# Four-layer residual recurrent stack (conditioned GRU, hash-routed expert layer, gated leaky recurrence, tanh RNN) as one hand-synchronised raw Bass kernel

A Trainium2 kernel in raw Bass, reviewed for correctness before it was run.

## The reference

~~~python
import numpy as np
import jax
import jax.numpy as jnp
def _softmax(x, axis=-1):
    return jax.nn.softmax(x, axis=axis)
def _gelu(x):
    return jax.nn.gelu(x, approximate=True)
def _silu(x):
    return jax.nn.silu(x)
def _sigmoid(x):
    return jax.nn.sigmoid(x)
def _layernorm(x, axis=-1, eps=1e-05):
    m = jnp.mean(x, axis=axis, keepdims=True)
    v = jnp.var(x, axis=axis, keepdims=True)
    return (x - m) / jnp.sqrt(v + eps)
def _scatter_add(tgt, idx, src, axis=0):
    return tgt.at[idx].add(src)
def _segment_sum(src, seg, n):
    return jax.ops.segment_sum(src, seg, n)
kernel_name = 'mk_cond_resid_d4_seqx_r4_b38c88'
def setup_inputs(seed: int=0):
    np.random.seed(seed)
    _w = jnp.asarray
    def _rec_inputs():
        import jax
        import jax.numpy as jnp
        _rk = jax.random.key(seed)
        x = 4.136e-05 + 0.9999 * jax.random.normal(jax.random.fold_in(_rk, 1), (128, 64, 256), jnp.float32)
        _lenS = 64 - jax.random.randint(jax.random.fold_in(_rk, 7), (128,), 0, max(1, 64 // 4) + 1, jnp.int32)
        _lenS2 = 64 - jax.random.randint(jax.random.fold_in(_rk, 8), (128,), 0, max(1, 64 // 4) + 1, jnp.int32)
        cond_1024 = -0.00608245 + 1.00131 * jax.random.normal(jax.random.fold_in(_rk, 11), (128, 256), jnp.float32)
        itok_BxS_2_50255 = jax.random.randint(jax.random.fold_in(_rk, 12), (128, 64), 2, 12564, jnp.int32)
        return (x, cond_1024, itok_BxS_2_50255)
    x, cond_1024, itok_BxS_2_50255 = _rec_inputs()
    def _L0_cond_setup():
        import jax, jax.numpy as jnp
        import numpy as np
        B, T, D_IN, V_IN, E = (64, 128, 256, 256, 256)
        key = jax.random.key(seed)
        ks = jax.random.split(key, 16)
        s = 0.01
        return {'video': jax.random.normal(ks[0], (B, V_IN), jnp.float32), 'seq': jax.random.normal(ks[1], (B, T, D_IN), jnp.float32), 'W_z': jax.random.normal(ks[2], (D_IN, E), jnp.float32) * s, 'U_z': jax.random.normal(ks[3], (E, E), jnp.float32) * s, 'C_z': jax.random.normal(ks[4], (V_IN, E), jnp.float32) * s, 'b_z': jnp.zeros((E,), jnp.float32), 'W_r': jax.random.normal(ks[5], (D_IN, E), jnp.float32) * s, 'U_r': jax.random.normal(ks[6], (E, E), jnp.float32) * s, 'C_r': jax.random.normal(ks[7], (V_IN, E), jnp.float32) * s, 'b_r': jnp.zeros((E,), jnp.float32), 'W': jax.random.normal(ks[8], (D_IN, E), jnp.float32) * s, 'U': jax.random.normal(ks[9], (E, E), jnp.float32) * s, 'C': jax.random.normal(ks[10], (V_IN, E), jnp.float32) * s, 'b': jnp.zeros((E,), jnp.float32)}
    _L0_cond_all = _L0_cond_setup()
    _L0_cond_in = {k: v for k, v in _L0_cond_all.items() if k in ('W_z', 'U_z', 'C_z', 'b_z', 'W_r', 'U_r', 'C_r', 'b_r', 'W', 'U', 'C', 'b')}
    del _L0_cond_all
    def _L1_cond_setup():
        import jax, jax.numpy as jnp
        import numpy as np
        HASH_PRIME = 5099
        MIN_CAPACITY = 4
        key = jax.random.key(seed)
        ks = jax.random.split(key, 8)
        B, T, D, F, E = (8, 512, 256, 512, 16)
        return {'x': jax.random.normal(ks[0], (B, T, D), dtype=jnp.float32), 'token_ids': jax.random.randint(ks[1], (B, T), 0, 50257, dtype=jnp.int32), 'shift_state': jax.random.normal(ks[2], (B, D), dtype=jnp.float32), 'time_maa_k': jax.random.uniform(ks[3], (D,), dtype=jnp.float32), 'time_maa_r': jax.random.uniform(ks[4], (D,), dtype=jnp.float32), 'w_recept': jax.random.normal(ks[5], (D, D), dtype=jnp.float32) * 0.02, 'w_key': jax.random.normal(ks[6], (E, D, F), dtype=jnp.float32) * 0.02, 'w_value': jax.random.normal(ks[7], (E, F, D), dtype=jnp.float32) * 0.02}
    _L1_cond_all = _L1_cond_setup()
    _L1_cond_in = {k: v for k, v in _L1_cond_all.items() if k in ('time_maa_k', 'time_maa_r', 'w_recept', 'w_key', 'w_value')}
    del _L1_cond_all
    def _L2_cond_setup():
        import jax, jax.numpy as jnp
        import numpy as np
        LATENT = 256
        key = jax.random.key(seed)
        k1, k2, k3, k4 = jax.random.split(key, 4)
        B, T, D = (64, 128, LATENT)
        h_t = jax.random.normal(k1, (B, D), dtype=jnp.float32)
        z = jax.random.normal(k2, (B, T, D), dtype=jnp.float32)
        bound = 1.0 / np.sqrt(2 * D)
        W = jax.random.uniform(k3, (D, 2 * D), minval=-bound, maxval=bound, dtype=jnp.float32)
        b = jax.random.uniform(k4, (D,), minval=-bound, maxval=bound, dtype=jnp.float32)
        alpha = jnp.full((D,), 0.1, dtype=jnp.float32)
        return {'h_t': h_t, 'z': z, 'W': W, 'b': b, 'alpha': alpha}
    _L2_cond_all = _L2_cond_setup()
    _L2_cond_in = {k: v for k, v in _L2_cond_all.items() if k in ('W', 'b', 'alpha')}
    del _L2_cond_all
    def _L3_cond_setup():
        import jax, jax.numpy as jnp
        import numpy as np
        import math
        N, T, D, H = (128, 128, 256, 256)
        key = jax.random.key(seed)
        k1, k2, k3, k4 = jax.random.split(key, 4)
        x = jax.random.normal(k1, (N, T, D), dtype=jnp.float32)
        h0 = jax.random.normal(k2, (N, H), dtype=jnp.float32)
        Wx = jax.random.normal(k3, (D, H), dtype=jnp.float32) / math.sqrt(D)
        Wh = jax.random.normal(k4, (H, H), dtype=jnp.float32) / math.sqrt(H)
        b = jnp.zeros((H,), dtype=jnp.float32)
        return {'x': x, 'h0': h0, 'Wx': Wx, 'Wh': Wh, 'b': b}
    _L3_cond_all = _L3_cond_setup()
    _L3_cond_in = {k: v for k, v in _L3_cond_all.items() if k in ('Wx', 'Wh', 'b')}
    del _L3_cond_all
    return {'x': x, 'cond_1024': cond_1024, 'itok_BxS_2_50255': itok_BxS_2_50255, 'L0_cond_W_z': _L0_cond_in['W_z'], 'L0_cond_U_z': _L0_cond_in['U_z'], 'L0_cond_C_z': _L0_cond_in['C_z'], 'L0_cond_b_z': _L0_cond_in['b_z'], 'L0_cond_W_r': _L0_cond_in['W_r'], 'L0_cond_U_r': _L0_cond_in['U_r'], 'L0_cond_C_r': _L0_cond_in['C_r'], 'L0_cond_b_r': _L0_cond_in['b_r'], 'L0_cond_W': _L0_cond_in['W'], 'L0_cond_U': _L0_cond_in['U'], 'L0_cond_C': _L0_cond_in['C'], 'L0_cond_b': _L0_cond_in['b'], 'L1_cond_time_maa_k': _L1_cond_in['time_maa_k'], 'L1_cond_time_maa_r': _L1_cond_in['time_maa_r'], 'L1_cond_w_recept': _L1_cond_in['w_recept'], 'L1_cond_w_key': _L1_cond_in['w_key'], 'L1_cond_w_value': _L1_cond_in['w_value'], 'L2_cond_W': _L2_cond_in['W'], 'L2_cond_b': _L2_cond_in['b'], 'L2_cond_alpha': _L2_cond_in['alpha'], 'L3_cond_Wx': _L3_cond_in['Wx'], 'L3_cond_Wh': _L3_cond_in['Wh'], 'L3_cond_b': _L3_cond_in['b']}
def reference(x, cond_1024, itok_BxS_2_50255, L0_cond_W_z, L0_cond_U_z, L0_cond_C_z, L0_cond_b_z, L0_cond_W_r, L0_cond_U_r, L0_cond_C_r, L0_cond_b_r, L0_cond_W, L0_cond_U, L0_cond_C, L0_cond_b, L1_cond_time_maa_k, L1_cond_time_maa_r, L1_cond_w_recept, L1_cond_w_key, L1_cond_w_value, L2_cond_W, L2_cond_b, L2_cond_alpha, L3_cond_Wx, L3_cond_Wh, L3_cond_b):
    import jax
    import jax.numpy as jnp
    def _L0_cond_ref(video, seq, W_z, U_z, C_z, b_z, W_r, U_r, C_r, b_r, W, U, C, b):
        import jax, jax.numpy as jnp
        import numpy as np
        B, T, D_IN, V_IN, E = (64, 128, 256, 256, 256)
        vz = video @ C_z + b_z
        vr = video @ C_r + b_r
        vh = video @ C + b
        xz = jnp.einsum('btd,de->bte', seq, W_z)
        xr = jnp.einsum('btd,de->bte', seq, W_r)
        xh = jnp.einsum('btd,de->bte', seq, W)
        def step(h, xs):
            xzt, xrt, xht = xs
            z = jax.nn.sigmoid(xzt + h @ U_z + vz)
            r = jax.nn.sigmoid(xrt + h @ U_r + vr)
            hh = jnp.tanh(xht + r * h @ U + vh)
            h_new = (1.0 - z) * h + z * hh
            return (h_new, h_new)
        h0 = jnp.zeros((seq.shape[0], U.shape[0]), seq.dtype)
        xs = (jnp.swapaxes(xz, 0, 1), jnp.swapaxes(xr, 0, 1), jnp.swapaxes(xh, 0, 1))
        _, out_t = jax.lax.scan(step, h0, xs)
        return jnp.swapaxes(out_t, 0, 1)
    def _L1_cond_ref(x, token_ids, shift_state, time_maa_k, time_maa_r, w_recept, w_key, w_value):
        import jax, jax.numpy as jnp
        import numpy as np
        HASH_PRIME = 5099
        MIN_CAPACITY = 4
        B, T, D = x.shape
        E = w_key.shape[0]
        N = B * T
        C = max(MIN_CAPACITY, N // E)
        xprev = jnp.concatenate([shift_state[:, None, :], x[:, :-1]], axis=1)
        dxprev = xprev - x
        xk = x + dxprev * time_maa_k
        xr = x + dxprev * time_maa_r
        e_idx = token_ids.reshape(N).astype(jnp.int32) * HASH_PRIME % E
        onehot = (e_idx[:, None] == jnp.arange(E, dtype=jnp.int32)[None, :]).astype(jnp.int32)
        pos = jnp.take_along_axis(jnp.cumsum(onehot, axis=0), e_idx[:, None], axis=1)[:, 0] - 1
        keep = pos < C
        slot = jnp.where(keep, e_idx * C + pos, E * C)
        xk_flat = xk.reshape(N, D)
        buf = jnp.zeros((E * C + 1, D), dtype=x.dtype).at[slot].set(xk_flat)
        expert_in = buf[:E * C].reshape(E, C, D)
        h = jnp.square(jax.nn.relu(jnp.einsum('ecd,edf->ecf', expert_in, w_key)))
        expert_out = jnp.einsum('ecf,efd->ecd', h, w_value)
        out_pad = jnp.concatenate([expert_out.reshape(E * C, D), jnp.zeros((1, D), dtype=x.dtype)], axis=0)
        y = out_pad[slot].reshape(B, T, D)
        r = jax.nn.sigmoid(jnp.einsum('btd,ed->bte', xr, w_recept))
        return r * y
    def _L2_cond_ref(h_t, z, W, b, alpha):
        import jax, jax.numpy as jnp
        import numpy as np
        LATENT = 256
        D = h_t.shape[-1]
        Wh = W[:, :D]
        Wz = W[:, D:]
        leak = 1.0 - alpha
        def step(h, z_t):
            gate = jax.nn.sigmoid(h @ Wh.T + z_t @ Wz.T + b)
            h_new = jnp.tanh(h * leak + gate * z_t)
            return (h_new, h_new)
        _, hs = jax.lax.scan(step, h_t, jnp.swapaxes(z, 0, 1))
        return jnp.swapaxes(hs, 0, 1)
    def _L3_cond_ref(x, h0, Wx, Wh, b):
        import jax, jax.numpy as jnp
        import numpy as np
        import math
        N, T, D, H = (128, 128, 256, 256)
        xW = jnp.einsum('ntd,dh->nth', x, Wx) + b
        def step(h_prev, xw_t):
            h_next = jnp.tanh(h_prev @ Wh + xw_t)
            return (h_next, h_next)
        _, hs = jax.lax.scan(step, h0, jnp.swapaxes(xW, 0, 1))
        return jnp.swapaxes(hs, 0, 1)
    x = x + _L0_cond_ref(cond_1024, x, L0_cond_W_z, L0_cond_U_z, L0_cond_C_z, L0_cond_b_z, L0_cond_W_r, L0_cond_U_r, L0_cond_C_r, L0_cond_b_r, L0_cond_W, L0_cond_U, L0_cond_C, L0_cond_b)
    x = x + _L1_cond_ref(x, itok_BxS_2_50255, cond_1024, L1_cond_time_maa_k, L1_cond_time_maa_r, L1_cond_w_recept, L1_cond_w_key, L1_cond_w_value)
    x = x + _L2_cond_ref(cond_1024, x, L2_cond_W, L2_cond_b, L2_cond_alpha)
    x = x + _L3_cond_ref(x, cond_1024, L3_cond_Wx, L3_cond_Wh, L3_cond_b)
    return x
_drawn_inputs = setup_inputs
def setup_inputs(seed=0):
    import zlib
    import numpy as np
    out = dict(_drawn_inputs(seed))
    spreads = {'L0_cond_b_z': (0.0, 0.8),
     'L0_cond_b_r': (0.0, 2.0),
     'L0_cond_b': (0.0, 0.1),
     'L2_cond_alpha': (0.10000000149011612, 0.6),
     'L3_cond_b': (0.0, 2.0)}
    factors = {'L0_cond_W_z': 5.86,
     'L0_cond_U_z': 32.864,
     'L0_cond_C_z': 8.0,
     'L0_cond_W_r': 64.0,
     'L0_cond_U_r': 64.0,
     'L0_cond_C_r': 64.0,
     'L1_cond_time_maa_k': 5.515,
     'L1_cond_time_maa_r': 8.0,
     'L1_cond_w_recept': 8.0,
     'L1_cond_w_key': 3.051,
     'L1_cond_w_value': 2.776,
     'L2_cond_b': 200.0,
     'L0_cond_U': 5.153,
     'L3_cond_Wh': 4.893}
    for name, (base, spread) in spreads.items():
        noise = np.random.default_rng([zlib.crc32(name.encode()), seed]).standard_normal(out[name].shape)
        drawn = base * np.exp(spread * noise) if base else spread * noise
        out[name] = jnp.asarray(drawn.astype(out[name].dtype))
    for name, factor in factors.items():
        out[name] = (out[name] * factor).astype(out[name].dtype)
    return out
~~~

## The kernel

A first version; none has passed the check yet.

The kernel keeps the whole activation sequence resident in SBUF, transposed so that features sit on partitions and batch on the free axis, and updates it in place layer by layer. Layer 0 overlaps the next step's input projections with the current recurrent step, while receptance and expert dispatch trail one step behind. Expert rows are scattered to DRAM by computed slot, run through double-buffered expert weights, and gathered back while layers 2 and 3 run as a skewed pipeline. All ordering between the five engines uses monotonic semaphores whose wait values are computed from the step index.

~~~python
import numpy as np
from contextlib import ExitStack
import concourse.bass as bass
import concourse.mybir as mybir
F32 = mybir.dt.float32
I32 = mybir.dt.int32
U32 = mybir.dt.uint32
ALU = mybir.AluOpType
ACT = mybir.ActivationFunctionType
AX = mybir.AxisListType
P = 128
B, T, D = 128, 64, 256
K = D // P
W = K * B
E, F = 16, 512
C = B * T // E
FT = F // P
ST = C // P
NSLOT = E * C
HASH = 5099 % E
NVEC = 8
V_BZ, V_BR, V_BH, V_MK, V_MR, V_B2, V_AL, V_B3 = range(NVEC)
(W_Z, W_R, W_H, U_Z, U_R, U_H, C_Z, C_R, C_H, W_REC, L2_H, L2_Z, L3_X, L3_H) = range(14)
NW = 14
def build(nc, x, cond, ids, mats, vecs, w_key, w_value, out, rows, yrows):
    with ExitStack() as ctx:
        def sb(name, shape, dt=F32):
            return ctx.enter_context(nc.sbuf_tensor(name, shape, dt))
        def sem(name):
            return ctx.enter_context(nc.semaphore(name))
        bank = [ctx.enter_context(nc.psum_tensor(f"bank{i}", [P, 512], F32)) for i in range(8)]
        xs = sb("xs", [P, (T + 1) * W])
        rr = sb("rr", [P, T * W])
        wm = sb("wm", [P, NW, K, D])
        vec = sb("vec", [P, NVEC, K])
        ident = sb("ident", [P, P])
        vr, vz, vc = (sb(n, [P, W]) for n in ("vr", "vz", "vc"))
        leak_t, b2_t = sb("leak_t", [P, W]), sb("b2_t", [P, W])
        leak = sb("leak", [P, K])
        h = sb("h", [P, 2, W])
        rg, zg, hh = sb("rg", [P, W]), sb("zg", [P, W]), sb("hh", [P, W])
        rh, wh, ph = sb("rh", [P, W]), sb("wh", [P, W]), sb("ph", [P, W])
        dx = sb("dx", [P, 2, W])
        mixed = sb("mixed", [P, 2, W])
        xk, xr = mixed[:, 0, :], mixed[:, 1, :]
        row = sb("row", [P, 2, D])
        slot_i = sb("slot_i", [P, T], I32)
        idx = sb("idx", [P, 2], I32)
        wk = sb("wk", [P, 2, K, F])
        wv = sb("wv", [P, 2, FT, D])
        ein = sb("ein", [P, 2, ST, D])
        einT = sb("einT", [P, K, C])
        hid = wm[:, 0:4, :, :].rearrange("p m k d -> p (m k d)").rearrange("p (f c) -> p f c", f=FT)
        yo = wm[:, 4:8, :, :].rearrange("p m k d -> p (m k d)").rearrange("p (u s d) -> p u s d", u=2, s=ST)
        hrel = wm[:, 8:10, :, :].rearrange("p m k d -> p (m k d)").rearrange("p (u c) -> p u c", u=2)
        ET = E * T
        onehot = rr[:, 0:ET].rearrange("p (e t) -> p e t", t=T)
        onehot_f = rr[:, 0:ET]
        eidx = rr[:, ET:2 * ET].rearrange("p (e t) -> p e t", t=T)
        carry = rr[:, 2 * ET:3 * ET]
        count = rr[:, 3 * ET:4 * ET]
        count3 = count.rearrange("p (e t) -> p e t", t=T)
        total = rr[:, 4 * ET:4 * ET + E]
        before = rr[:, 4 * ET + E:4 * ET + 2 * E]
        lower = rr[:, 4 * ET + 64:4 * ET + 64 + P]
        ef = rr[:, 5 * ET:5 * ET + T]
        pos = rr[:, 5 * ET + T:5 * ET + 2 * T]
        keep = rr[:, 5 * ET + 2 * T:5 * ET + 3 * T]
        slot_f = rr[:, 5 * ET + 3 * T:5 * ET + 4 * T]
        id_i = sb("id_i", [P, T], I32)
        zeros = sb("zeros", [P, W])
        x_in = sem("x_in")
        w_in = sem("w_in")
        c_in = sem("c_in")
        id_in = sem("id_in")
        zfill = sem("zfill")
        zeros_set = sem("zeros_set")
        consts = sem("consts")
        const_step = sem("const_step")
        route_step = sem("route_step")
        total_ready = sem("total_ready")
        before_mm = sem("before_mm")
        slots_ready = sem("slots_ready")
        v_mm = sem("v_mm")
        v_ready = sem("v_ready")
        h_ready = sem("h_ready")
        r_proj, z_proj, c_proj = sem("r_proj"), sem("z_proj"), sem("c_proj")
        rv_ready, zv_ready, cv_ready = sem("rv_ready"), sem("zv_ready"), sem("cv_ready")
        r_mm, z_mm, c_mm = sem("r_mm"), sem("z_mm"), sem("c_mm")
        r_sig, z_sig, c_tanh = sem("r_sig"), sem("z_sig"), sem("c_tanh")
        rh_ready, wh_ready, ph_ready = sem("rh_ready"), sem("wh_ready"), sem("ph_ready")
        x1_ready, dx_ready = sem("x1_ready"), sem("dx_ready")
        xk_ready, xr_ready = sem("xk_ready"), sem("xr_ready")
        rec_mm, rec_sig = sem("rec_mm"), sem("rec_sig")
        tr_mm, row_ready = sem("tr_mm"), sem("row_ready")
        idx_ready = sem("idx_ready")
        scat = [sem("scat0"), sem("scat1")]
        ex_in = [sem("ex_in0"), sem("ex_in1")]
        einT_mm, einT_ready = sem("einT_mm"), sem("einT_ready")
        h_mm, rel_ready, hid_ready = sem("h_mm"), sem("rel_ready"), sem("hid_ready")
        o_mm, o_ready = sem("o_mm"), sem("o_ready")
        y_out = [sem("y_out0"), sem("y_out1")]
        idy_ready = sem("idy_ready")
        gath = [sem("gath0"), sem("gath1")]
        yT_mm, ry_ready, x2_ready = sem("yT_mm"), sem("ry_ready"), sem("x2_ready")
        h2_ready, h3_ready = sem("h2_ready"), sem("h3_ready")
        hl_ready = sem("hl_ready")
        g_proj, gb_ready, g_mm, g_sig = sem("g_proj"), sem("gb_ready"), sem("g_mm"), sem("g_sig")
        gz_ready, pre_ready = sem("gz_ready"), sem("pre_ready")
        x3_ready, p3_mm, out_ready = sem("x3_ready"), sem("p3_mm"), sem("out_ready")
        stored = sem("stored")
        h2, h3 = h, mixed
        g2 = rg
        gz, pre, hl = rh, ph, wh
        ZROWS = 512
        N_ZFILL = NSLOT // ZROWS
        def at(t, k=None):
            return bass.ds(t * W, W) if k is None else bass.ds(t * W + k * B, B)
        def half(k):
            return slice(k * B, (k + 1) * B)
        block = ctx.enter_context(nc.Block())
        @block.sync
        def _(sp):
            sp.dma_start(id_i[:, :], ids).then_inc(id_in, 16)
            sp.dma_start(xs[:, 0:W], cond).then_inc(c_in, 16)
            sp.dma_start(vec[:, :, :], vecs).then_inc(c_in, 16)
            with sp.Fori(0, T // 2) as n:
                sp.wait_ge(x_in, n * 16)
                sp.dma_start(xs[:, bass.ds((2 * n + 1) * W, 2 * W)], x[:, bass.ds(n * 2 * W, 2 * W)]).then_inc(x_in, 16)
            sp.wait_ge(scat[0], 16 * (T // 2))
            sp.wait_ge(scat[1], 16 * (T // 2))
            def load(e, u):
                sp.dma_start(ein[:, u, :, :],
                             rows[bass.ds(e * C, C), :].rearrange("(s p) d -> p s d", p=P)).then_inc(ex_in[u], 16)
                sp.dma_start(wk[:, u, :, :], w_key[:, bass.ds(e * K * F, K * F)]
                             .rearrange("p (k f) -> p k f", k=K)).then_inc(ex_in[u], 16)
                sp.dma_start(wv[:, u, :, :], w_value[:, bass.ds(e * FT * D, FT * D)]
                             .rearrange("p (f d) -> p f d", f=FT)).then_inc(ex_in[u], 16)
            def store(e, u):
                sp.wait_ge(o_ready, (e + 1) * ST)
                sp.dma_start(yrows[bass.ds(e * C, C), :].rearrange("(s p) d -> p s d", p=P),
                             yo[:, u, :, :]).then_inc(y_out[u], 16)
            for e in range(2):
                load(e, e)
            with sp.Fori(1, E // 2) as n:
                for u in range(2):
                    sp.wait_ge(o_mm, (2 * n + u - 1) * ST)
                    load(2 * n + u, u)
                    store(2 * n + u - 2, u)
            for e in range(E - 2, E):
                store(e, e % 2)
            with sp.Fori(0, T // 2) as n:
                sp.wait_ge(out_ready, 2 * n + 2)
                sp.dma_start(out[:, bass.ds(n * 2 * W, 2 * W)], xs[:, bass.ds((2 * n + 1) * W, 2 * W)]).then_inc(stored, 16)
            sp.wait_ge(stored, 16 * (T // 2))
        @block.tensor
        def _(pe):
            R, Z, H = bank[0:2], bank[2:4], bank[4:6]
            REC, TR = bank[6], bank[7]
            def prod(dst, m, rhs, start, stop):
                for o in range(K):
                    for k in range(K):
                        mm = pe.matmul(dst[:, half(o)], wm[:, m, k, o * P:(o + 1) * P], rhs(k),
                                       start=start and o == 0 and k == 0,
                                       stop=stop and k == K - 1, skip_group_check=True)
                return mm
            pe.wait_ge(c_in, 32)
            pe.wait_ge(w_in, 16)
            for i, (m, dst) in enumerate(((C_R, R[0]), (C_Z, Z[0]), (C_H, H[0]))):
                prod(dst, m, lambda k: xs[:, half(k)], True, True).then_inc(v_mm, 1)
            pe.wait_ge(total_ready, 1)
            pe.matmul(REC[:, 0:E], lower, total, start=True, stop=True).then_inc(before_mm, 1)
            def x_at(t):
                return lambda k: xs[:, at(t + 1, k)]
            def receptance(t, first=False):
                pe.wait_ge(xr_ready, t + 1)
                if not first:
                    pe.wait_ge(rec_sig, t)
                prod(REC, W_REC, lambda k: xr[:, half(k)], True, True).then_inc(rec_mm, 1)
            def turn_rows(t, first=False):
                pe.wait_ge(xk_ready, t + 1)
                if not first:
                    pe.wait_ge(row_ready, t)
                for k in range(K):
                    mm = pe.transpose(TR[:, k * P:(k + 1) * P], xk[:, half(k)], ident[:, :])
                mm.then_inc(tr_mm, 1)
            def step(t, u, first=False, last=False):
                hp = lambda k: h[:, u, half(k)]
                pe.wait_ge(h_ready, t + 1)
                pe.wait_ge(rv_ready, t + 1)
                prod(R[u], U_R, hp, False, True).then_inc(r_mm, 1)
                pe.wait_ge(zv_ready, t + 1)
                prod(Z[u], U_Z, hp, False, True).then_inc(z_mm, 1)
                if not last:
                    pe.wait_ge(x_in, (t + 2 + (u == 0)) * 8)
                    prod(R[1 - u], W_R, x_at(t + 1), True, False).then_inc(r_proj, 1)
                pe.wait_ge(cv_ready, t + 1)
                pe.wait_ge(rh_ready, t + 1)
                prod(H[u], U_H, lambda k: rh[:, half(k)], False, True).then_inc(c_mm, 1)
                if not last:
                    prod(Z[1 - u], W_Z, x_at(t + 1), True, False).then_inc(z_proj, 1)
                    prod(H[1 - u], W_H, x_at(t + 1), True, False).then_inc(c_proj, 1)
                if not first:
                    receptance(t - 1, first=isinstance(t, int) and t == 1)
                    turn_rows(t - 1, first=isinstance(t, int) and t == 1)
            pe.wait_ge(x_in, 16)
            pe.wait_ge(v_ready, 3)
            prod(R[0], W_R, x_at(0), True, False).then_inc(r_proj, 1)
            prod(Z[0], W_Z, x_at(0), True, False).then_inc(z_proj, 1)
            prod(H[0], W_H, x_at(0), True, False).then_inc(c_proj, 1)
            step(0, 0, first=True)
            step(1, 1)
            with pe.Fori(1, T // 2 - 1) as n:
                step(2 * n, 0)
                step(2 * n + 1, 1)
            step(T - 2, 0)
            step(T - 1, 1, last=True)
            receptance(T - 1)
            turn_rows(T - 1)
            TT, HB, OB = bank[0:2], bank[2:4], bank[4:6]
            def turn_in(e, u, n, first=False):
                pe.wait_ge(ex_in[u], (n + 1) * 48)
                if not first:
                    pe.wait_ge(einT_ready, e * K)
                for k in range(K):
                    for s in range(ST):
                        mm = pe.transpose(TT[k][:, s * P:(s + 1) * P], ein[:, u, s, k * P:(k + 1) * P], ident[:, :])
                    mm.then_inc(einT_mm, 1)
            def hidden(e, u, first=False):
                pe.wait_ge(einT_ready, (e + 1) * K)
                for f in range(FT):
                    if not (first and f < 2):
                        pe.wait_ge(rel_ready, e * FT + f - 1)
                    for k in range(K):
                        mm = pe.matmul(HB[f % 2][:, :], wk[:, u, k, f * P:(f + 1) * P], einT[:, k, :],
                                       start=k == 0, stop=k == K - 1)
                    mm.then_inc(h_mm, 1)
            def project(e, u, first=False):
                pe.wait_ge(hid_ready, (e + 1) * FT)
                for s in range(ST):
                    if not (first and s < 2):
                        pe.wait_ge(o_ready, e * ST + s - 1)
                    for f in range(FT):
                        mm = pe.matmul(OB[s % 2][:, 0:D], hid[:, f, s * P:(s + 1) * P], wv[:, u, f, :],
                                       start=f == 0, stop=f == FT - 1)
                    mm.then_inc(o_mm, 1)
            turn_in(0, 0, 0, first=True)
            hidden(0, 0, first=True)
            turn_in(1, 1, 0)
            project(0, 0, first=True)
            hidden(1, 1)
            turn_in(2, 0, 1)
            project(1, 1)
            with pe.Fori(1, E // 2 - 1) as n:
                hidden(2 * n, 0)
                turn_in(2 * n + 1, 1, n)
                project(2 * n, 0)
                hidden(2 * n + 1, 1)
                turn_in(2 * n + 2, 0, n + 1)
                project(2 * n + 1, 1)
            hidden(E - 2, 0)
            turn_in(E - 1, 1, E // 2 - 1)
            project(E - 2, 0)
            hidden(E - 1, 1)
            project(E - 1, 1)
            G, Q, Y = bank[0:2], bank[2:4], bank[6:8]
            def turn_y(t, u, m, first=False):
                pe.wait_ge(gath[u], (m + 1) * 16)
                if not first:
                    pe.wait_ge(ry_ready, t - 1)
                for k in range(K):
                    mm = pe.transpose(Y[u][:, k * B:(k + 1) * B], row[:, u, k * P:(k + 1) * P], ident[:, :])
                mm.then_inc(yT_mm, 1)
            def proj2(t, u):
                pe.wait_ge(x2_ready, t + 1)
                prod(G[u], L2_Z, x_at(t), True, False).then_inc(g_proj, 1)
            def l3(t, u, first=False):
                pe.wait_ge(x3_ready, t + 1)
                prod(Q[u], L3_X, x_at(t), True, False)
                pe.wait_ge(h3_ready, t + 1)
                prod(Q[u], L3_H, lambda k: h3[:, u, half(k)], False, True).then_inc(p3_mm, 1)
            def cstep(t, u, m, first=False, n_left=None):
                pe.wait_ge(h2_ready, t + 1)
                pe.wait_ge(gb_ready, t + 1)
                prod(G[u], L2_H, lambda k: h2[:, u, half(k)], False, True).then_inc(g_mm, 1)
                if n_left is None or n_left > 1:
                    proj2(t + 1, 1 - u)
                if not first:
                    l3(t - 1, 1 - u)
                if n_left is None or n_left > 3:
                    turn_y(t + 3, 1 - u, m)
            turn_y(0, 0, 0, first=True)
            turn_y(1, 1, 0, first=True)
            turn_y(2, 0, 1)
            proj2(0, 0)
            cstep(0, 0, 1, first=True)
            cstep(1, 1, 2)
            with pe.Fori(1, T // 2 - 2) as n:
                cstep(2 * n, 0, n + 1)
                cstep(2 * n + 1, 1, n + 2)
            for t in range(T - 4, T):
                cstep(t, t % 2, (t + 3) // 2, n_left=T - t)
            l3(T - 1, 1)
        @block.scalar
        def _(act):
            act.dma_start(wm[:, :, :, :], mats).then_inc(w_in, 16)
            R, Z, H = bank[0:2], bank[2:4], bank[4:6]
            REC, TR = bank[6], bank[7]
            def tail(t, u, n, first=False):
                act.wait_ge(rec_mm, t + 1)
                act.activation(rr[:, at(t)], REC[:, 0:W], ACT.Sigmoid).then_inc(rec_sig, 1)
                act.wait_ge(tr_mm, t + 1)
                if not first:
                    act.wait_ge(scat[u], n * 16)
                act.activation(row[:, u, :], TR[:, 0:D], ACT.Copy).then_inc(row_ready, 1)
            def gates(t, u):
                act.wait_ge(r_mm, t + 1)
                act.activation(rg[:, :], R[u][:, 0:W], ACT.Sigmoid).then_inc(r_sig, 1)
                act.wait_ge(z_mm, t + 1)
                act.activation(zg[:, :], Z[u][:, 0:W], ACT.Sigmoid).then_inc(z_sig, 1)
                act.wait_ge(c_mm, t + 1)
                act.activation(hh[:, :], H[u][:, 0:W], ACT.Tanh).then_inc(c_tanh, 1)
            act.wait_ge(slots_ready, 1)
            gates(0, 0)
            gates(1, 1)
            tail(0, 0, 0, first=True)
            gates(2, 0)
            tail(1, 1, 0, first=True)
            gates(3, 1)
            tail(2, 0, 1)
            with act.Fori(2, T // 2) as n:
                gates(2 * n, 0)
                tail(2 * n - 1, 1, n - 1)
                gates(2 * n + 1, 1)
                tail(2 * n, 0, n)
            tail(T - 1, 1, T // 2 - 1)
            HB, OB = bank[2:4], bank[4:6]
            def expert(e, u, n, first=False):
                for f in range(FT):
                    act.wait_ge(h_mm, e * FT + f + 1)
                    if not (first and f < 2):
                        act.wait_ge(hid_ready, e * FT + f - 1)
                    act.activation(hrel[:, f % 2, :], HB[f % 2][:, :], ACT.Relu).then_inc(rel_ready, 1)
                for s in range(ST):
                    act.wait_ge(o_mm, e * ST + s + 1)
                    if s == 0 and n is not None:
                        act.wait_ge(y_out[u], n * 16)
                    act.activation(yo[:, u, s, :], OB[s % 2][:, 0:D], ACT.Copy).then_inc(o_ready, 1)
            expert(0, 0, None, first=True)
            expert(1, 1, None)
            with act.Fori(1, E // 2) as n:
                expert(2 * n, 0, n)
                expert(2 * n + 1, 1, n)
            G, Q = bank[0:2], bank[2:4]
            def l2(t, u):
                act.wait_ge(g_mm, t + 1)
                act.activation(g2[:, :], G[u][:, 0:W], ACT.Sigmoid).then_inc(g_sig, 1)
                act.wait_ge(pre_ready, t + 1)
                act.activation(h2[:, 1 - u, :], pre[:, :], ACT.Tanh).then_inc(h2_ready, 1)
            def l3(t, u, first=False):
                act.wait_ge(p3_mm, t + 1)
                if not first:
                    act.wait_ge(out_ready, t - 1)
                for k in range(K):
                    a = act.activation(h3[:, 1 - u, half(k)], Q[u][:, half(k)], ACT.Tanh,
                                       bias=vec[:, V_B3, k:k + 1])
                a.then_inc(h3_ready, 1)
            l2(0, 0)
            l2(1, 1)
            l3(0, 0, first=True)
            l2(2, 0)
            l3(1, 1, first=True)
            l2(3, 1)
            l3(2, 0)
            with act.Fori(2, T // 2) as n:
                l2(2 * n, 0)
                l3(2 * n - 1, 1)
                l2(2 * n + 1, 1)
                l3(2 * n, 0)
            l3(T - 1, 1)
        @block.vector
        def _(dve):
            R, Z, H = bank[0:2], bank[2:4], bank[4:6]
            REC = bank[6]
            dve.memset(zeros[:, :], 0.0).then_inc(zeros_set, 1)
            dve.memset(h[:, 0, :], 0.0).then_inc(h_ready, 1)
            chain = [0]
            def link(ins):
                chain[0] += 1
                ins.then_inc(route_step, 1)
                dve.wait_ge(route_step, chain[0])
            dve.wait_ge(id_in, 16)
            link(dve.tensor_single_scalar(id_i[:, :], id_i[:, :], E - 1, ALU.bitwise_and))
            link(dve.tensor_single_scalar(id_i[:, :], id_i[:, :], float(HASH), ALU.mult))
            link(dve.tensor_single_scalar(id_i[:, :], id_i[:, :], E - 1, ALU.bitwise_and))
            link(dve.tensor_copy(ef, id_i[:, :]))
            dve.wait_ge(consts, 3)
            link(dve.tensor_tensor(onehot, eidx, ef.unsqueeze(1).broadcast_to([P, E, T]), ALU.is_equal))
            link(dve.tensor_tensor_scan(count, carry, onehot_f, 0.0, ALU.mult, ALU.add))
            dve.tensor_copy(total, count3[:, :, T - 1:T].rearrange("p e t -> p (e t)")).then_inc(total_ready, 1)
            dve.wait_ge(before_mm, 1)
            link(dve.tensor_copy(before, REC[:, 0:E]))
            link(dve.tensor_tensor(count3, count3, before.unsqueeze(2).broadcast_to([P, E, T]), ALU.add))
            link(dve.tensor_tensor(count, count, onehot_f, ALU.mult))
            link(dve.tensor_reduce(pos, count3.rearrange("p e t -> p t e"), AX.X, ALU.add))
            link(dve.tensor_single_scalar(keep, pos, float(C), ALU.is_le))
            link(dve.tensor_scalar(slot_f, ef, float(C), float(-1 - NSLOT), ALU.mult, ALU.add))
            link(dve.tensor_tensor(slot_f, slot_f, pos, ALU.add))
            link(dve.tensor_tensor(slot_f, slot_f, keep, ALU.mult))
            dve.tensor_scalar(slot_i[:, :], slot_f, float(NSLOT), None, ALU.add).then_inc(slots_ready, 1)
            dve.wait_ge(c_in, 32)
            for i, (dst, src, v) in enumerate(((vr, R[0], V_BR), (vz, Z[0], V_BZ), (vc, H[0], V_BH))):
                dve.wait_ge(v_mm, i + 1)
                for k in range(K):
                    a = dve.tensor_scalar(dst[:, half(k)], src[:, half(k)], vec[:, v, k:k + 1], None, ALU.add)
                a.then_inc(v_ready, 1)
            link(dve.tensor_scalar(leak[:, :], vec[:, V_AL, :], -1.0, 1.0, ALU.mult, ALU.add))
            dve.tensor_copy(leak_t[:, :].rearrange("p (k b) -> p k b", k=K),
                            leak[:, :].unsqueeze(2).broadcast_to([P, K, B])).then_inc(v_ready, 1)
            dve.tensor_copy(b2_t[:, :].rearrange("p (k b) -> p k b", k=K),
                            vec[:, V_B2, :].unsqueeze(2).broadcast_to([P, K, B])).then_inc(v_ready, 1)
            dve.wait_ge(v_ready, 5)
            def add_cond(t, proj, dst, v, ready):
                dve.wait_ge(proj, t + 1)
                dve.tensor_tensor(dst[:, 0:W], dst[:, 0:W], v[:, :], ALU.add).then_inc(ready, 1)
            def mix(t, u, first=False):
                dve.wait_ge(dx_ready, t + 1)
                if not first:
                    dve.wait_ge(tr_mm, t)
                    dve.wait_ge(rec_mm, t)
                for dst, v, ready in ((xr, V_MR, xr_ready), (xk, V_MK, xk_ready)):
                    for k in range(K):
                        a = dve.scalar_tensor_tensor(dst[:, half(k)], dx[:, u, half(k)], vec[:, v, k:k + 1],
                                                     xs[:, at(t + 1, k)], ALU.mult, ALU.add)
                    a.then_inc(ready, 1)
            def step(t, u, first=False, last=False):
                hp, hn = h[:, u, :], h[:, 1 - u, :]
                dve.wait_ge(r_sig, t + 1)
                dve.tensor_tensor(rh[:, :], rg[:, :], hp, ALU.mult).then_inc(rh_ready, 1)
                dve.wait_ge(z_sig, t + 1)
                dve.scalar_tensor_tensor(wh[:, :], zg[:, :], 1.0, hp, ALU.subtract, ALU.mult).then_inc(wh_ready, 1)
                if not last:
                    add_cond(t + 1, r_proj, R[1 - u], vr, rv_ready)
                dve.wait_ge(c_tanh, t + 1)
                dve.tensor_tensor(ph[:, :], zg[:, :], hh[:, :], ALU.mult).then_inc(ph_ready, 1)
                dve.wait_ge(wh_ready, t + 1)
                dve.wait_ge(ph_ready, t + 1)
                if not first:
                    dve.wait_ge(x1_ready, t)
                dve.tensor_tensor(hn, ph[:, :], wh[:, :], ALU.subtract).then_inc(h_ready, 1)
                if not last:
                    add_cond(t + 1, z_proj, Z[1 - u], vz, zv_ready)
                    add_cond(t + 1, c_proj, H[1 - u], vc, cv_ready)
                mix(t, u, first=first)
            add_cond(0, r_proj, R[0], vr, rv_ready)
            add_cond(0, z_proj, Z[0], vz, zv_ready)
            add_cond(0, c_proj, H[0], vc, cv_ready)
            dve.wait_ge(h_ready, 1)
            step(0, 0, first=True)
            step(1, 1)
            with dve.Fori(1, T // 2 - 1) as n:
                step(2 * n, 0)
                step(2 * n + 1, 1)
            step(T - 2, 0)
            step(T - 1, 1, last=True)
            TT = bank[0:2]
            def copy_in(e, first=False):
                for k in range(K):
                    dve.wait_ge(einT_mm, e * K + k + 1)
                    if k == 0 and not first:
                        dve.wait_ge(h_mm, e * FT)
                    dve.tensor_copy(einT[:, k, :], TT[k][:, :]).then_inc(einT_ready, 1)
            def square(e, first=False):
                for f in range(FT):
                    dve.wait_ge(rel_ready, e * FT + f + 1)
                    if f == 0 and not first:
                        dve.wait_ge(o_mm, e * ST)
                    dve.tensor_tensor(hid[:, f, :], hrel[:, f % 2, :], hrel[:, f % 2, :], ALU.mult).then_inc(hid_ready, 1)
            copy_in(0, first=True)
            square(0, first=True)
            copy_in(1)
            with dve.Fori(1, E - 1) as e:
                square(e)
                copy_in(e + 1)
            square(E - 1)
            G, Y = bank[0:2], bank[6:8]
            dve.wait_ge(o_mm, E * ST)
            dve.tensor_copy(h2[:, 0, :], xs[:, 0:W]).then_inc(h2_ready, 1)
            dve.tensor_copy(h3[:, 0, :], xs[:, 0:W]).then_inc(h3_ready, 1)
            def gate_y(t, u):
                dve.wait_ge(yT_mm, t + 1)
                dve.tensor_tensor(rr[:, at(t)], Y[u][:, 0:W], rr[:, at(t)], ALU.mult).then_inc(ry_ready, 1)
            def bias2(t, u):
                dve.wait_ge(g_proj, t + 1)
                dve.tensor_tensor(G[u][:, 0:W], G[u][:, 0:W], b2_t[:, :], ALU.add).then_inc(gb_ready, 1)
            def cstep(t, u, n_left=None):
                if n_left is None or n_left > 1:
                    bias2(t + 1, 1 - u)
                dve.wait_ge(g_sig, t + 1)
                dve.wait_ge(x2_ready, t + 1)
                dve.tensor_tensor(gz[:, :], g2[:, :], xs[:, at(t + 1)], ALU.mult).then_inc(gz_ready, 1)
                dve.wait_ge(gz_ready, t + 1)
                dve.wait_ge(hl_ready, t + 1)
                dve.tensor_tensor(pre[:, :], gz[:, :], hl[:, :], ALU.add).then_inc(pre_ready, 1)
                if n_left is None or n_left > 3:
                    gate_y(t + 3, 1 - u)
                dve.wait_ge(h2_ready, t + 2)
                dve.tensor_tensor(xs[:, at(t + 1)], xs[:, at(t + 1)], h2[:, 1 - u, :], ALU.add).then_inc(x3_ready, 1)
            gate_y(0, 0)
            gate_y(1, 1)
            gate_y(2, 0)
            bias2(0, 0)
            with dve.Fori(0, T // 2 - 2) as n:
                cstep(2 * n, 0)
                cstep(2 * n + 1, 1)
            for t in range(T - 4, T):
                cstep(t, t % 2, n_left=T - t)
        @block.gpsimd
        def _(pool):
            def own_wait():
                pool.wait_ge(zeros_set, 1)
            pool.wait_ge(zeros_set, 1)
            with pool.Fori(0, N_ZFILL) as i:
                pool.dma_start(rows[bass.ds(i * ZROWS, ZROWS), :].rearrange("(p s) d -> p s d", p=P),
                               zeros[:, :].unsqueeze(1).broadcast_to([P, ZROWS // P, D])).then_inc(zfill, 16)
            pool.dma_start(yrows[NSLOT:NSLOT + 1, :], zeros[0:1, :]).then_inc(zfill, 16)
            pool.memset(lower, 1.0).then_inc(const_step, 1)
            pool.memset(ident[:, :], 0.0).then_inc(const_step, 1)
            pool.memset(carry, 1.0).then_inc(const_step, 1)
            pool.iota(eidx, [[1, E], [0, T]], base=0, channel_multiplier=0,
                      allow_small_or_imprecise_dtypes=True).then_inc(consts, 1)
            pool.wait_ge(const_step, 3)
            pool.affine_select(carry.rearrange("p (e t) -> p e t", t=T), carry.rearrange("p (e t) -> p e t", t=T),
                               pattern=[[0, E], [1, T]], compare_op=ALU.is_gt, fill=0.0,
                               base=0, channel_multiplier=0).then_inc(consts, 1)
            pool.affine_select(lower, lower, pattern=[[1, P]], compare_op=ALU.is_gt, fill=0.0,
                               base=0, channel_multiplier=-1).then_inc(consts, 1)
            pool.affine_select(ident[:, :], ident[:, :], pattern=[[-1, P]], compare_op=ALU.not_equal, fill=1.0,
                               base=0, channel_multiplier=1).then_inc(consts, 1)
            pool.wait_ge(slots_ready, 1)
            pool.wait_ge(zfill, 16 * (N_ZFILL + 1))
            last_slot, zero_row = pool.to_reg(NSLOT - 1), pool.to_reg(NSLOT)
            def scatter(t, u, n, first=False):
                if not first:
                    pool.wait_ge(scat[u], n * 16)
                pool.tensor_copy(idx[:, u:u + 1], slot_i[:, bass.ds(t, 1)]).then_inc(idx_ready, 1)
                own_wait()
                pool.wait_ge(idx_ready, t + 1)
                pool.wait_ge(row_ready, t + 1)
                pool.indirect_dma_start(rows, bass.IndirectOffsetOnAxis(idx[:, u:u + 1], axis=0), row[:, u, :], None,
                                        bounds_check=last_slot, oob_is_err=False).then_inc(scat[u], 16)
            def step(t, u, first=False):
                own_wait()
                pool.wait_ge(h_ready, t + 2)
                pool.tensor_tensor(xs[:, at(t + 1)], xs[:, at(t + 1)], h[:, 1 - u, :], ALU.add).then_inc(x1_ready, 1)
                own_wait()
                pool.wait_ge(x1_ready, t + 1)
                if not first:
                    pool.wait_ge(xk_ready, t - 1)
                pool.tensor_tensor(dx[:, u, :], xs[:, at(t)], xs[:, at(t + 1)], ALU.subtract).then_inc(dx_ready, 1)
            step(0, 0, first=True)
            step(1, 1, first=True)
            scatter(0, 0, 0, first=True)
            step(2, 0)
            scatter(1, 1, 0, first=True)
            step(3, 1)
            scatter(2, 0, 1)
            with pool.Fori(2, T // 2) as n:
                step(2 * n, 0)
                scatter(2 * n - 1, 1, n - 1)
                step(2 * n + 1, 1)
                scatter(2 * n, 0, n)
            scatter(T - 1, 1, T // 2 - 1)
            pool.wait_ge(y_out[0], 16 * (E // 2))
            pool.wait_ge(y_out[1], 16 * (E // 2))
            pool.wait_ge(scat[1], 16 * (T // 2))
            pool.wait_ge(scat[0], 16 * (T // 2))
            def gather(t, u, n, first=False):
                if not first:
                    pool.wait_ge(gath[u], n * 16)
                    pool.wait_ge(yT_mm, t - 1)
                pool.tensor_copy(idx[:, u:u + 1], slot_i[:, bass.ds(t, 1)]).then_inc(idy_ready, 1)
                copied = t + 1 if first or isinstance(t, int) else pool.snap(t + 1)
                own_wait()
                pool.wait_ge(idy_ready, copied)
                pool.indirect_dma_start(row[:, u, :], None, yrows, bass.IndirectOffsetOnAxis(idx[:, u:u + 1], axis=0),
                                        bounds_check=zero_row, oob_is_err=False).then_inc(gath[u], 16)
            def add_y(t):
                own_wait()
                pool.wait_ge(ry_ready, t + 1)
                pool.tensor_tensor(xs[:, at(t + 1)], xs[:, at(t + 1)], rr[:, at(t)], ALU.add).then_inc(x2_ready, 1)
            def decay(t, u):
                pool.wait_ge(h2_ready, t + 1)
                pool.tensor_tensor(hl[:, :], h2[:, u, :], leak_t[:, :], ALU.mult).then_inc(hl_ready, 1)
            def add_h3(t, u):
                own_wait()
                pool.wait_ge(h3_ready, t + 2)
                pool.tensor_tensor(xs[:, at(t + 1)], xs[:, at(t + 1)], h3[:, 1 - u, :], ALU.add).then_inc(out_ready, 1)
            def cstep(t, u, n, first=False, n_left=None):
                decay(t, u)
                if not first:
                    add_h3(t - 2, u)
                if n_left is None or n_left > 3:
                    add_y(t + 3)
                if n_left is None or n_left > 5:
                    gather(t + 5, 1 - u, n)
            for t in range(2):
                gather(t, t, 0, first=True)
            for t in range(2, 5):
                gather(t, t % 2, t // 2)
            for t in range(3):
                add_y(t)
            cstep(0, 0, 2, first=True)
            cstep(1, 1, 3, first=True)
            with pool.Fori(1, T // 2 - 3) as n:
                cstep(2 * n, 0, n + 2)
                cstep(2 * n + 1, 1, n + 3)
            for t in range(T - 6, T):
                cstep(t, t % 2, (t + 5) // 2, n_left=T - t)
            for t in range(T - 2, T):
                add_h3(t, t % 2)
def _halves(a):
    return a.reshape(K, P, -1).transpose(1, 0, 2)
def kernel(x, cond_1024, itok_BxS_2_50255, L0_cond_W_z, L0_cond_U_z, L0_cond_C_z, L0_cond_b_z, L0_cond_W_r,
           L0_cond_U_r, L0_cond_C_r, L0_cond_b_r, L0_cond_W, L0_cond_U, L0_cond_C, L0_cond_b,
           L1_cond_time_maa_k, L1_cond_time_maa_r, L1_cond_w_recept, L1_cond_w_key, L1_cond_w_value,
           L2_cond_W, L2_cond_b, L2_cond_alpha, L3_cond_Wx, L3_cond_Wh, L3_cond_b):
    import concourse.bacc as bacc
    from concourse.bass_utils import run_bass_kernel_spmd
    a = np.asarray
    l2 = a(L2_cond_W).T
    mats = [L0_cond_W_z, L0_cond_W_r, L0_cond_W, L0_cond_U_z, L0_cond_U_r, L0_cond_U, L0_cond_C_z, L0_cond_C_r,
            L0_cond_C, a(L1_cond_w_recept).T, l2[:D], l2[D:], L3_cond_Wx, L3_cond_Wh]
    vecs = [L0_cond_b_z, L0_cond_b_r, L0_cond_b, L1_cond_time_maa_k, L1_cond_time_maa_r, L2_cond_b, L2_cond_alpha,
            L3_cond_b]
    laid = {
        "x": a(x).reshape(B, T, K, P).transpose(3, 1, 2, 0).reshape(P, T * W),
        "cond": a(cond_1024).reshape(B, K, P).transpose(2, 1, 0).reshape(P, W),
        "ids": a(itok_BxS_2_50255),
        "mats": np.stack([_halves(a(m)) for m in mats], 1),
        "vecs": np.stack([a(v).reshape(K, P).T for v in vecs], 1),
        "w_key": a(L1_cond_w_key).reshape(E, K, P, F).transpose(2, 0, 1, 3).reshape(P, E * K * F),
        "w_value": a(L1_cond_w_value).reshape(E, FT, P, D).transpose(2, 0, 1, 3).reshape(P, E * FT * D),
    }
    laid = {n: np.ascontiguousarray(v) for n, v in laid.items()}
    nc = bacc.Bacc("TRN2", target_bir_lowering=False, num_devices=1)
    args = [nc.dram_tensor(n, v.shape, mybir.dt.from_np(v.dtype), kind="ExternalInput").ap() for n, v in laid.items()]
    out = nc.dram_tensor("out", (P, T * W), F32, kind="ExternalOutput").ap()
    rows = nc.dram_tensor("rows", (NSLOT, D), F32, kind="Internal").ap()
    yrows = nc.dram_tensor("yrows", (NSLOT + 1, D), F32, kind="Internal").ap()
    build(nc, *args, out, rows, yrows)
    r = run_bass_kernel_spmd(nc, [laid], core_ids=[0])
    got = r.results[0]["out"]
    return got.reshape(P, T, K, B).transpose(3, 1, 2, 0).reshape(B, T, D)
~~~

## The check

The check is the build for the chip, then a run in the instruction-level simulator with its race detector on. The run must end, and the outputs must be finite and agree with the reference within bounds. The ways it can end:

A. it passes
B. a data race: two accesses to the same memory (SBUF, PSUM or DRAM) that nothing orders, a PSUM bank conflict among them
C. a semaphore race: a wait that different increments can meet, or an increment or clear that is not ordered with a wait and can change what the wait sees
D. deadlock or hang: instructions wait on each other for ever, whether the build finds the cycle, the simulator stops, or the run times out
E. NaN or inf turns up in an output or on the way
F. wrong values: finite, but they differ from the reference by more than the check allows
G. a read of memory that was never written or still holds another tile's data, or an access out of bounds
H. the build refuses the kernel: no space, an operand or instruction that the hardware rules do not allow, or a check of the builder such as low-precision accumulation
I. the chip stops the program with an error

## The review, before the run

**Input stream, `x_in` (least trusted).** SP loads two time steps per DMA in `sp.Fori(0, T // 2)`, each with `.then_inc(x_in, 16)`. That is 32 trips, so `x_in` ends at 512 and nothing else increments it. Chunk n holds x[2n] and x[2n+1].

Before projecting x[t+1], PE executes `pe.wait_ge(x_in, (t + 2 + (u == 0)) * 8)`. The value actually needed is 16·((t+1)//2 + 1). That is 8(t+2) for even t and 8(t+3) for odd t, so the extra term belongs to u == 1. The code adds it for u == 0.

- Odd t waits too low. At t=1, x[2] is in chunk 1 and needs 32, but the wait is 24. Trainium skill page "DMA: Bandwidth & Descriptors" says only the full 16 means all data landed, so 24 is a half-finished chunk. If the simulator adds 16 at once, 24 is met only at 32 and the read is ordered, because SP serialises chunks with `sp.wait_ge(x_in, n * 16)`.
- Even t waits too high. The loop `pe.Fori(1, T // 2 - 1)` reaches t=60 with (60+3)·8 = 504, which is met. Then `step(T - 2, 0)` has t=62, u=0, `last=False`, so the wait is (62+2+1)·8 = 520. `x_in` stops at 512, so the wait is never met.

At that point PE has issued the R and Z products of step 62 but not `r_proj` number 64 or `c_mm` number 63. DVE waits in `add_cond(t + 1, r_proj, ...)` for 64. ACT waits for `c_mm` 63. Pool waits for `h_ready` 64. SP waits on `scat[0]` for 512. No engine can move, whatever the timing.

**Layer 0 otherwise.**
- R/Z/H banks alternate. PE rewrites bank 1-u only after `h_ready` t+1, which follows `c_tanh` t and hence ACT's reads. Safe.
- `start` is set only at o=0,k=0. It clears the whole bank's bits, so o=1 overwrites first and then accumulates. DVE's in-place bias add leaves the bits set, so the U product adds. Safe.
- `h` slots: `hn` waits `x1_ready` t, which covers Pool's read two steps back. Safe.
- `dx`, `xr`, `xk` and `row` reuse is guarded by `xk_ready`, `rec_mm`, `tr_mm` and `scat[u]`, with counts matching t. Safe.
- `r * h @ U` groups as (r·h)@U, and `ph - wh` gives (1-z)h + z·hh. Correct.

**Routing.** `HASH` is 11 mod 16. The scan resets at t=0 and `lower` is strictly p<i. `slot` is e·512+pos-1, or 8192 when dropped, and the scatter bound 8191 skips those. The temporaries in `rr` finish before `slots_ready`, which ACT awaits. `ident` is covered by Pool order ahead of `dx_ready`. `rows` is zero-filled, and Pool waits for all 17 DMAs. Two scatters may be in flight, but their kept slots are unique. A detector treating `rows` as one range could object.

**Experts.** `hid`, `yo` and `hrel` alias `wm[:, 0:10]`, all dead after layer 0. PE order before `h_mm` protects them, and L2/L3 matrices start at 10. The `ex_in` value 48(n+1), the `o_mm` guards and the `y_out` counts match.

**Layers 2 and 3.** `h`, `mixed`, `rg`, `rh`, `ph` and `wh` are reused after `o_mm` reaches 64. The skewed counts for `x2_ready`, `gb_ready` and `out_ready` are consistent. The formulas match the reference.

**Space and build.** SBUF use is about 211,000 bytes per partition against about 212,992 usable, so it fits narrowly. PSUM uses exactly eight banks, and there are about 71 semaphores. The rearrange of `count3[:, :, T - 1:T]` merges a size-1 dimension, a small build risk.

The remaining doubt is whether the detector models partial DMA counts and objects to the 24 at t=1 before the run reaches t=62.

Chances: A 2, B 11, C 5, D 75, E 1, F 1, G 1, H 3, I 1.

Forecast: D.

## The result

The version failed with a semaphore race.

~~~text
SemaphoreRace: PE (I-239) waits for semaphore $100 x_in >= 24, which can be met part-way through SP (I-77) (incremented it to 32): on hardware the wait may pass before all of it has landed.
~~~

## The repair

A later version passed the same check. Against the failing version:

~~~diff
--- before.py
+++ after.py
@@ -109,6 +109,7 @@
         gz_ready, pre_ready = sem("gz_ready"), sem("pre_ready")
         x3_ready, p3_mm, out_ready = sem("x3_ready"), sem("p3_mm"), sem("out_ready")
         stored = sem("stored")
+        pool_paced = sem("pool_paced")
         h2, h3 = h, mixed
         g2 = rg
         gz, pre, hl = rh, ph, wh
@@ -192,7 +193,7 @@
                 pe.wait_ge(zv_ready, t + 1)
                 prod(Z[u], U_Z, hp, False, True).then_inc(z_mm, 1)
                 if not last:
-                    pe.wait_ge(x_in, (t + 2 + (u == 0)) * 8)
+                    pe.wait_ge(x_in, (t + 2 + u) * 8)
                     prod(R[1 - u], W_R, x_at(t + 1), True, False).then_inc(r_proj, 1)
                 pe.wait_ge(cv_ready, t + 1)
                 pe.wait_ge(rh_ready, t + 1)
@@ -580,9 +581,8 @@
                     pool.wait_ge(gath[u], n * 16)
                     pool.wait_ge(yT_mm, t - 1)
                 pool.tensor_copy(idx[:, u:u + 1], slot_i[:, bass.ds(t, 1)]).then_inc(idy_ready, 1)
-                copied = t + 1 if first or isinstance(t, int) else pool.snap(t + 1)
-                own_wait()
-                pool.wait_ge(idy_ready, copied)
+                pool.wait_ge(idy_ready, t + 1)
+                pool.sem_inc(pool_paced, 1)
                 pool.indirect_dma_start(row[:, u, :], None, yrows, bass.IndirectOffsetOnAxis(idx[:, u:u + 1], axis=0),
                                         bounds_check=zero_row, oob_is_err=False).then_inc(gath[u], 16)
             def add_y(t):
~~~

## Which parts matter

Each of these was run through the same check:

- only the part of the repair at lines 112 to 112 (from `h2, h3 = h, mixed`) of the failing version: failed with a semaphore race, as before
- only the part of the repair at lines 195 to 195 (from `pe.wait_ge(x_in, (t + 2 + (u == 0)) * 8)`) of the failing version: passed the check

## Why

**The fault.** The fault is one line in PE's layer 0 `step`: `pe.wait_ge(x_in, (t + 2 + (u == 0)) * 8)`. It guards `prod(R[1 - u], W_R, x_at(t + 1), True, False)`, which reads x[t+1].

SP fills `xs` two time steps per DMA, and each DMA carries `.then_inc(x_in, 16)`. Before issuing chunk n, SP executes `sp.wait_ge(x_in, n * 16)`. Chunk 0 therefore raises `x_in` from 0 to 16 and brings x[0] and x[1]. Chunk 1 raises it from 16 to 32 and brings x[2] and x[3]. A count means "landed" only when it is a multiple of 16.

The value needed for x[t+1] is 16·((t+1)//2 + 1). That is 8(t+2) for even t and 8(t+3) for odd t. The correction of one belongs to odd t, where u is 1, but the line adds it when u is 0. The resulting waits are 8(t+3) for even t and 8(t+2) for odd t. Each is an odd multiple of 8, so every wait up to t=61 falls half-way through a chunk's increment; the one at t=62 lies past the last chunk.

**How the message arises.** `step(0, 0, first=True)` waits for (0+2+1)·8 = 24, and `step(1, 1)` waits for (1+2+0)·8 = 24. Chunk 1 is the DMA that takes `x_in` to 32, so 24 lies strictly inside its increment. That is the message: a wait for `x_in >= 24` that can be met part-way through SP's DMA. The message gives I-239 and no step, so whether it is step 0 or step 1 is not settled. Step 0 comes first in code order.

The two kinds of step differ in consequence. At t=0, x[1] is in chunk 0. SP issues chunk 1 only after `x_in` has reached 16, so any count of 24 implies chunk 0 has landed. At t=1, x[2] is in chunk 1 itself, and 24 says only that part of it is there.

**A second consequence of the same line.** In `step(T - 2, 0)`, t is 62, u is 0 and `last` is false, so the wait is (62+2+1)·8 = 520. SP's 32 chunks stop at 512 and nothing else increments `x_in`, so the wait could not be met. The reported failure is the earlier fault, so this hang is arithmetic from the code and was not seen in a run.

**The repair.** The line becomes `pe.wait_ge(x_in, (t + 2 + u) * 8)`. It gives 16 at t=0, 32 at t=1 and 512 at t=62. For every t from 0 to 62 it equals the full count of the chunk that holds x[t+1]. It cures the ordering rather than hiding it: each wait now names a completed DMA. It also brings the largest wait down to 512, which removes the unreachable 520. Run alone, this one-line change passed the check.

The rest of the diff has nothing to do with this failure. Declaring `pool_paced` alone failed with a semaphore race as before. The rewrite inside `gather` (dropping `own_wait()` and the snapped `copied`, adding `pool.sem_inc(pool_paced, 1)`) was not run by itself. The kernel passes with the old `gather`, so the check does not need that rewrite. What else it may serve is not shown.

## On a chip

It would do harm on a chip: by the code's arithmetic the wait for 520 at t=62 can never be met, so the kernel would hang there whatever the timing. At odd t, PE could also read part of x[t+1] before it has landed, because the Trainium skill page "DMA: Bandwidth & Descriptors" says an intermediate count does not tell which bytes have arrived. Whether PE would actually reach an odd step early enough to read stale data is not shown.

## The review in hindsight

The review named the right line, derived the right requirement and called 24 at t=1 "a half-finished chunk", yet forecast D and gave C only 5.

What went wrong is the weight. The review wrote "If the simulator adds 16 at once, 24 is met only at 32 and the read is ordered", and named as its remaining doubt whether the detector models partial DMA counts. The forecast then leaned on the checker judging only the values it happens to produce. The check includes a race detector, and the page cited one sentence earlier says that only the full 16 means landed.

"Even t waits too high" also stopped short. At t=0 the wait is 24, and the review's own 504 at t=60 lies between 496 and 512. Those waits are half-counts too, so the very first `step` already carries one.

The question was which failure comes first. Half-count waits stand at steps 0 and 1, while the 520 stands at step 62. The arithmetic for 520 is correct, and the runs shown do not contradict it, but the check reported a half-count wait instead.

## What to carry to other kernels

When one DMA brings several loop steps, tabulate each consumer's wait for an even and an odd step and for the last one. Each value should be a multiple of 16, should equal the count after the chunk that holds the data, and should not exceed the producer's total. Check also that the producer waits for each chunk before it issues the next, as SP does here: with two DMAs in flight on one semaphore, even a multiple of 16 can be reached before the earlier one has landed. The detector can report a wait that falls inside one DMA's increment of 16; whether it also objects where serialised issue means the bytes being read have already landed is not settled by this message. When one wrong formula yields several faults, the earliest in execution is the one likely to be reported.
